# A change to a kernel

A Trainium2 kernel in raw Bass. Each change is traced through the code before it is run; then its result is given, and at the end why.

## The inputs

From the reference program:

~~~python
kernel_name = 'mk_early_fusion_d1_tok_img1024_r4_052d98'
~~~

The reference program's inputs, by name, type and shape:

~~~text
x: float32 [64, 3, 96, 96]
txt: float32 [64, 77, 256]
L0_tok_pixel_masks: float32 [4, 1, 168, 168]
L0_tok_conv_w: float32 [256, 3, 14, 14]
L0_tok_class_emb: float32 [256]
L0_tok_la_ln_q_g: float32 [256]
L0_tok_la_ln_q_b: float32 [256]
L0_tok_la_wq: float32 [256, 256]
L0_tok_la_ln_kv_g: float32 [256]
L0_tok_la_ln_kv_b: float32 [256]
L0_tok_la_wkv: float32 [256, 512]
L0_tok_la_proj_w: float32 [256, 256]
L0_tok_la_proj_b: float32 [256]
L0_tok_ga_ln_q_g: float32 [256]
L0_tok_ga_ln_q_b: float32 [256]
L0_tok_ga_wq: float32 [256, 256]
L0_tok_ga_ln_kv_g: float32 [256]
L0_tok_ga_ln_kv_b: float32 [256]
L0_tok_ga_wkv: float32 [256, 512]
L0_tok_ga_proj_w: float32 [256, 256]
L0_tok_ga_proj_b: float32 [256]
L0_tok_mod_w: float32 [256, 256]
L0_tok_mod_b: float32 [256]
L0_attn_ln_g: float32 [256]
L0_attn_ln_b: float32 [256]
L0_attn_w_qkv: float32 [256, 768]
L0_attn_b_qkv: float32 [768]
L0_attn_w_rel: float32 [16, 16]
L0_attn_w_out: float32 [256, 256]
L0_attn_b_out: float32 [256]
L0_ffn_expert_weights: float32 [2048, 2]
L0_ffn_expert_indices: int32 [2048, 2]
L0_ffn_w1_A: float32 [512, 256]
L0_ffn_w1_B: float32 [512, 1024]
L0_ffn_w2_A: float32 [512, 1024]
L0_ffn_w2_B: float32 [512, 256]
~~~

## The kernel

This version passes the check below. Parts that the changes do not touch are left out, as marked.

~~~python
from contextlib import ExitStack
import math
import numpy as np
import concourse.bass as bass
from concourse import mybir
F32, I32, U16 = mybir.dt.float32, mybir.dt.int32, mybir.dt.uint16
ALU = mybir.AluOpType
ACT = mybir.ActivationFunctionType
X = mybir.AxisListType.X
NB, CIN, IMG = 64, 3, 96
C = 256
PS, CS, WIN = 14, 3, 2
NW = CS * CS
HW = WIN * WIN
TXT, T = 77, 82
H8, DH8 = 8, 32
NH, HD = 16, 16
HG, NT = 4, 4
GW = HG * T
NE, RANK, FF, TOPK = 8, 64, 1024, 2
NTOK = 2048
NTILE = 39
# ... lines 23 to 25 left out
PCH = 128
H_LOADS = ((0, 3), (3, 6), (6, 20), (20, 30), (30, 41))
# ... lines 28 to 39 left out
def tokenizer_block(nc, ctx, S, I, R, A, L, big, pout, cout, ident_all, banks):
# ... lines 41 to 59 left out
    def sb(name, shape, dt=F32):
        return ctx.enter_context(nc.sbuf_tensor(name, shape, dt))
    wqkv, cols, mhalf = A["wqkv"], A["cols"], A["mhalf"]
    addri, entry = R["addri"], R["entry"]
    slots = R["list"].rearrange("p j -> (p j)").rearrange("(n a) -> n a", a=1)
    patches = big[0:PCH, 0:18 * 5 * 128].rearrange("p (n q t) -> p n q t", n=18, q=5)
    H = big[:, 0:NB * T // 128 * C].rearrange("p (n c) -> p n c", c=C)
    (agg, aggT, loutT, lout, wpj, wmod, gwkv, gwpj, gv, mod_row, gbv_row, cls_row, bkv_row, xn, xT, qv, sc, sx, ssum, rsum, stats, mv, rs,
     sg, sgx, sgs, sgr, sel, gaggT, wgs, bs, pe) = (L[name] for name in LATE)
    kv_half = [A["qk"][:].rearrange("p k n -> p (k n)")[:, 0:NW * 2 * C].rearrange("p (n c) -> p n c", c=2 * C), L["kv"]]
    kv = kv_half[0]
    cwT = sb("cwT", [PCH, 5, C])
# ... lines 72 to 79 stand in the diff
    gq = sb("gq", [128, C]); wg1 = sb("wg1", [128, 2, C]); wgs0 = sb("wgs0", [128, 2, H8])
    PS8 = [banks[:, k, :] for k in range(8)]
    upper = sb("upper", [128, 128]); ones = sb("r_ones", [128, 128]); steps = sb("steps", [128, NSLOT + NN])
    keep = sb("keep", [128, NE, NN])
    ei = sb("ei", [128, NN], I32); ef = sb("ef", [128, NN]); ec = sb("ec", [128, NN]); ew = sb("ew", [128, NN])
    ok = sb("ok", [128, NN])
    hit, total, upto, rank, more = (kv[:, k, 0:NE * NN].rearrange("p (e n) -> p e n", e=NE) for k in range(5))
    ntile = sb("ntile", [128, NE]); tend = sb("tend", [128, NE]); base = sb("base", [128, NE]); one8 = sb("one8", [128, NE])
# ... lines 88 to 96 left out
    def stat_of(item):
        kind, h, k = item
# ... lines 99 to 103 left out
    def sync(sp):
        sp.dma_start(cwT[:], I["conv_rows"]).then_inc(S["conv_in"], 16)
        for k, (lo, hi) in enumerate(GROUPS):
# ... lines 107 to 147 left out
        for k, (lo, hi) in enumerate(H_LOADS[:NFIRST]):
# ... lines 149 to 211 left out
    def tensor(te):
# ... lines 213 to 230 left out
        def shift_rows(k, w, cols_, dst):
# ... lines 232 to 245 left out
        def project(n):
            kind = items[n][0]
            te.wait_ge(S["xT_ready"], n + 1)
            if n >= 2:
                te.wait_ge(S["proj_read"], n - 1)
            if kind in ("kv", "q"):
                te.wait_ge(S["w_scaled"], 4)
            else:
                te.wait_ge(S["gw_scaled"], 4)
            bank = PS8[6 + n % 2]
            if kind == "lg":
                te.wait_ge(S["wgs_ready"], 2)
                for c in range(2):
                    te.matmul(bank[0:H8, C:C + 128], wgs[:, c, :], xT[:, n % 2, c, :], start=(c == 0), stop=(c == 1))
            w = {"kv": wkv, "q": wq, "gq": gwq, "lg": gwkv}[kind]
            lo = C if kind == "lg" else 0
            for c in range(2):
                mm = te.matmul(bank[:, 0:C], xT[:, n % 2, c, :], w[:, c, lo:lo + C], start=(c == 0), stop=(c == 1))
            if kind == "kv":
                h = items[n][1]
                before = [m for m in range(n % 2, n, 2) if items[m][0] == "kv" and items[m][1] == h]
                if before:
                    te.wait_ge(S["v_read"], v_count[items[before[-1]]])
                te.wait_ge(S["pe_ready"], 9 * h + 9)
                for c in range(2):
                    mm = te.matmul(PS8[n % 2][:, 0:C], xT[:, n % 2, c, :], w[:, c, C:2 * C], start=(c == 0), stop=(c == 1))
            mm.then_inc(S["proj_ps"], 1)
# ... lines 273 to 410 left out
    def scalar(act):
# ... lines 412 to 478 left out
        for n in range(11, 22):
# ... lines 480 to 482 left out
            if n == 12:
                act.wait_ge(S["bias_ps"], 1)
                for c in range(2):
                    ins = act.activation(wqkv[:, c, :], wqkv[:, c, :], ACT.Copy, scale=cols[:, 16 + c:17 + c])
# ... lines 487 to 494 left out
            if n == 17:
                act.wait_ge(S["a_w_in"], 16 * 7)
                act.wait_ge(S["a_step"], 2)
                for a in range(2):
                    for t in range(2):
                        act.activation(A["qadd"][:, a, t, :], A["qrel"][:, a, :], ACT.Identity, bias=A["bown"][:, a, t:t + 1])
                        ins = act.activation(A["kadd"][:, a, t, :], A["kt0"][:, a, :], ACT.Identity, bias=A["bown"][:, a, 2 + t:3 + t],
# ... lines 502 to 505 left out
    def vector(v):
# ... lines 507 to 518 left out
        for e in range(NE):
            ins = v.tensor_scalar(hit[:, e, :], ec[:], float(e), None, ALU.is_equal)
# ... lines 521 to 549 left out
        def chain(ins):
            chain.n += 1
            ins.then_inc(S["tk_step"], 1)
# ... lines 553 to 566 left out
        def normalise(n):
            kind, h, k = items[n]
            src = {"kv": pe[:, k, :], "q": red[:, h, :], "gq": cls[:], "lg": lout[:, h, :]}[kind]
            m = stat_of(items[n])
            v.wait_ge(S["rs_ready"], rs_count[items[n]])
            if n >= 2:
                v.wait_ge(S["xT_ps"], n - 1)
            v.tensor_scalar(xn[:, n % 2, :], src, mv[:, m, 0:1], rs[:, m:m + 1], ALU.subtract, ALU.mult).then_inc(S["xn_ready"], 1)
        def consume(n):
            kind, h, k = items[n]
            bank = PS8[6 + n % 2]
            v.wait_ge(S["proj_ps"], n + 1)
# ... lines 579 to 585 stand in the diff
                v.tensor_scalar(sg[:], bank[0:H8, C:C + 128], bs[:], None, ALU.add)
                v.tensor_tensor(gv[:], bank[:, 0:C], gbv_row[:], ALU.add).then_inc(S["proj_read"], 1)
            v.wait_ge(S["proj_read"], n + 1)
        def dots(h, k):
            part = kv_half[h]
            chain(v.tensor_tensor(part[:, k, 0:C], part[:, k, 0:C], qv[:], ALU.mult))
            chain(v.tensor_reduce(sc[:, k, :], part[:, k, 0:C].rearrange("p (h d) -> p h d", h=H8), X, ALU.add))
        def softmax_shift():
            chain(v.tensor_scalar(sc[:], sc[:], float(C) ** -0.5, None, ALU.mult))
            chain(v.tensor_reduce(sx[:], sc[:].rearrange("p n h -> p h n"), X, ALU.max))
            v.tensor_tensor(sc[:], sc[:], sx[:].unsqueeze(1).to_broadcast([128, NW, H8]), ALU.subtract).then_inc(S["sc_shifted"], 1)
# ... lines 597 to 605 left out
        def token_stats(n):
            v.wait_ge(S["h_in%d" % sum(n >= lo for lo, _ in H_LOADS[1:])], 16)
            v.bn_stats(A["stats"][:, n % 2, :], H[:, n, :]).then_inc(S["a_st"], 1)
            v.wait_ge(S["a_st"], n + 1)
            v.bn_aggr(A["mv6"][:, n, :], A["stats"][:, n % 2, :]).then_inc(S["a_mv_ready"], 1)
        def normal_stats(n):
            v.wait_ge(S["h_in%d" % sum(n >= lo for lo, _ in H_LOADS[1:])], 16)
            v.bn_stats(A["stats"][:, n % 2, :], H[:, n, :]).then_inc(S["a_st"], 1)
# ... lines 614 to 621 left out
        def read_quarter(k):
# ... lines 623 to 626 left out
            for a in range(2):
                ins = v.scalar_tensor_tensor(out=dst[:, 0, a, t, :].rearrange("p (b t) -> p b t", b=4),
# ... lines 629 to 647 left out
        def global_shift(h):
            s3 = sg[:].rearrange("p (w b) -> p w b", w=HW)
            chain(v.tensor_reduce(sgx[:], s3.rearrange("p w b -> p b w"), X, ALU.max))
            v.tensor_tensor(s3, s3, sgx[:].unsqueeze(1).to_broadcast([H8, HW, HB]), ALU.subtract).then_inc(S["sg_shifted"], 1)
        def global_divide(h):
# ... lines 653 to 656 left out
            v.tensor_tensor(s3, s3, sgr[:].unsqueeze(1).to_broadcast([H8, HW, HB]), ALU.mult).then_inc(S["sg_ready"], 1)
        def global_weigh(h):
            v.wait_ge(S["tail_ps"], 7 * h + 5)
            g3 = gv[:].rearrange("p (h d) -> p h d", h=H8)
            v.tensor_tensor(g3, g3, PS8[4][:, 0:H8].unsqueeze(2).to_broadcast([128, H8, DH8]), ALU.mult).then_inc(S["prodg_ready"], 1)
# ... lines 662 to 666 left out
        for k in range(4):
            v.tensor_copy(shiftb[:, k, :, :], shift(k).unsqueeze(2).to_broadcast([128, 2, 128])).then_inc(S["shiftb_ready"], 1)
        for n in range(9):
# ... lines 670 to 676 stand in the diff
        normalise(1)
        mean_patch(0)
        for n in range(10):
            if n + 2 < 10:
                normalise(n + 2)
# ... lines 682 to 684 left out
            if n == 8:
                v.wait_ge(S["shift_ps"], 2)
                v.tensor_copy(gbq_row[:], PS8[4][:, 0:C]).then_inc(S["shift_rows"], 1)
                v.tensor_copy(gbv_row[:], PS8[4][:, C:2 * C]).then_inc(S["shift_rows"], 1)
# ... lines 689 to 701 left out
        v.wait_ge(S["shift_rows"], 4)
# ... lines 703 to 719 left out
        for c in range(2):
            ins = v.tensor_scalar(wgs[:, c, :], wgs0[:, c, :], gain(3, c), None, ALU.mult)
        ins.then_inc(S["wgs_ready"], 1)
        mean_patch(1)
        for n in range(11, 22):
# ... lines 725 to 740 left out
            if n == 15:
# ... lines 742 to 747 left out
                for a in range(2):
                    v.tensor_scalar(A["bown"][:, a, 0:2], cols[:, 20:22], A["ownq"][:, a:a + 1], None, ALU.mult)
                    ins = v.tensor_scalar(A["bown"][:, a, 2:4], cols[:, 22:24], A["own"][:, a:a + 1], None, ALU.mult)
                ins.then_inc(S["a_step"], 1)
# ... lines 752 to 755 left out
            if n == 18:
                v.wait_ge(S["kadd_half"], 1)
                for a in range(2):
                    for t in range(2):
                        ins = v.scalar_tensor_tensor(out=A["kadd"][:, a, t, :], in0=A["kt1"][:, a, :], scalar=A["wrel"][:, a, t, 1:2],
                                                     in1=A["kadd"][:, a, t, :], op0=ALU.mult, op1=ALU.add)
                ins.then_inc(S["a_step"], 1)
# ... lines 763 to 771 left out
                    token_stats(k)
        for n in range(6, 6 + NEARLY):
# ... lines 774 to 780 stand in the diff
    taken = [0]
    def part(parts, *shape):
        size = math.prod(shape)
        a = room[0:parts, taken[0]:taken[0] + size]
        taken[0] += size
# ... lines 786 to 790 left out
    L = {"agg": part(128, C), "aggT": part(128, 2, 128), "loutT": part(128, 2, 128), "lout": part(128, 2, C),
# ... lines 792 to 800 left out
def attention_space(sb):
    QT = 4 * T
    A = {"cols": sb("cols", [128, 26]), "wqkv": sb("wqkv", [128, 2, 3 * C]), "mhalf": sb("mhalf", [128, 3]),
# ... lines 804 to 814 left out
def attention_and_experts(nc, ctx, S, I, R, A, L, W, H, pc, ident_all, out, banks, old):
    NTL = NB * T // 128
    NQ = NB // 4
    QT = 4 * T
    RH, RA, RV = 1024, 512, 3
    tiles_of = [(QT * (q + 1) - 1) // 128 for q in range(NQ)]
    turn_at = [NB * n // NTL - 9 for n in range(NTL)]
    last_of = [(128 * n + 127) // T for n in range(NTL)]
# ... lines 823 to 829 stand in the diff
    def valued(b):
        return [n for n in range(NTL) if first_of[n] == b + 1]
    def pieces(lo, size, ring):
        a = lo % ring
# ... lines 834 to 843 stand in the diff
            uses.append(("qk", 4 * ((b + 1) // 4 + 1) + (b + 1) % 4))
        uses += [(kind, 0) for kind, at in LATE_USES if at == b]
        uses += earlier[3:4]
    place = {use: k for k, use in enumerate(uses)}
    to_act = ("xT", "val", "project")
    by_act = {use: 1 + sum(u[0] in to_act for u in uses[:k]) for k, use in enumerate(uses) if use[0] in to_act}
    by_dve = {use: 1 + sum(u[0] == "qk" for u in uses[:k]) for k, use in enumerate(uses) if use[0] == "qk"}
    def sb(name, shape, dt=F32):
        return ctx.enter_context(nc.sbuf_tensor(name, shape, dt))
# ... lines 853 to 855 left out
    stats, mv, rst, xh, hT, qT, kT = A["stats"], A["mv"], A["rst"], A["xh"], A["hT"], A["qT"], A["kT"]
    vs = A["vs"]; vv = sb("vv", [T, 4, NH, 32])
# ... lines 858 to 865 stand in the diff
    psS, psQ, psO = banks[:, 0:HG, :], banks[:, HG:HG + 3, :], banks[:, HG + 3, :]
    tokens = out.rearrange("b t c -> (b t) c")
    HB = NB // 2
    fused = R["fused"].rearrange("(b t) c -> b t c", t=T)
    NF, U = FF // 128, 4
    NPAIR = (NTILE + 1) // 2
    WA, WB = W["WA"], W["WB"]
# ... lines 873 to 905 left out
    def bank(use):
        return psQ[:, place[use] % 3, :]
    def sync(sp):
        def load(b):
# ... lines 910 to 917 left out
            if LATE_END <= b < LATE_END + 2:
                k = NFIRST + b - LATE_END
                lo, hi = H_LOADS[k]
                sp.dma_start(H[:, lo:hi, :], R["fused"][128 * lo:128 * hi, :].rearrange("(n p) c -> p n c", p=128)).then_inc(S["h_in%d" % k], 16)
# ... lines 922 to 925 left out
        def turn_pair(p):
            if p < 2:
                for k in range(2):
                    sp.wait_ge(S["fx_sent%d" % k], 16 * NX // 2 * TOPK)
            elif p < 4:
                sp.wait_ge(S["pair_turned%d" % (p % 2)], turned_pairs(p - 2))
                for k in range(4):
                    sp.wait_ge(S["v_in%d" % k], 16 * v_pieces[NB - 4 + k])
            else:
                sp.wait_ge(S["f_xT_ready"], p - 1)
# ... lines 936 to 947 stand in the diff
                    lo, hi = max(128 * n, T * k), min(128 * n + 128, T * k + T)
# ... lines 949 to 962 stand in the diff
        for u in range(U):
            sp.wait_ge(S["y_sent%d" % u], 16 * len(range(u, NTILE, U)))
        rows = R["rows"][0:NTOK * TOPK, :].rearrange("(n p k) c -> p n k c", p=128, k=TOPK)
        for n in range(0, NX, 2):
            sp.dma_start(yg_two(n), rows[:, n:n + 2, :, :]).then_inc(S["yg_in%d" % (n // 2)], 16)
        for n in range(0, NX, 2):
            sp.wait_ge(S["both_added"], n // 2 + 1)
            sp.dma_start(tokens[n * 128:(n + 2) * 128, :].rearrange("(n p) c -> p n c", p=128), xg[:, n:n + 2, :]).then_inc(S["res_out"], 16)
        sp.wait_ge(S["res_out"], 16 * NX // 2)
    def gpsimd(pool):
        def weigh_windows(lo, hi):
            vals = L["kv"][:, lo:hi, C:2 * C].rearrange("p n (h d) -> p n h d", h=H8)
            pool.wait_ge(S["sc_divided"], 1)
            pool.tensor_tensor(vals, vals, L["sc"][:, lo:hi, :].unsqueeze(3).to_broadcast([128, hi - lo, H8, DH8]), ALU.mult).then_inc(S["weighed"], 1)
        def add_windows(step):
            vals = L["kv"][:, :, C:2 * C]
            pool.wait_ge(S["weighed"], 3 + step)
            if step == 0:
                ins = pool.tensor_tensor(vals[:, 0:4, :], vals[:, 0:4, :], vals[:, 4:8, :], ALU.add)
            elif step == 1:
                ins = pool.tensor_tensor(vals[:, 0:2, :], vals[:, 0:2, :], vals[:, 2:4, :], ALU.add)
            elif step == 2:
                ins = pool.tensor_tensor(vals[:, 0, :], vals[:, 0, :], vals[:, 1, :], ALU.add)
            else:
                ins = pool.tensor_tensor(L["agg"], vals[:, 0, :], vals[:, 8, :], ALU.add)
            ins.then_inc(S["weighed"], 1)
# ... lines 989 to 1007 left out
        def add_row(n):
            pool.wait_ge(S["out_row_ready"], 1)
            pool.wait_ge(S["xh_ready"], n + 1)
            pool.tensor_tensor(H[:, n, :], H[:, n, :], out_row[:], ALU.add).then_inc(S["h_rowed"], 1)
        def add_project(n):
            pool.wait_ge(S["psQ_act"], by_act["project", n])
            pool.wait_ge(S["h_rowed"], n + 1)
            pool.tensor_tensor(H[:, n, :], H[:, n, :], po[:, n % 2, :], ALU.add).then_inc(S["res_ready"], 1)
        def normalise(n):
            pool.wait_ge(S["e_mv_ready"], 2 * n + 2)
            pool.tensor_scalar(ers[:, n % 2:n % 2 + 1], emv[:, n % 2, 1:2], EPS, 1.0, ALU.add, ALU.mult).then_inc(S["e_rs"], 1)
            pool.wait_ge(S["e_rs"], 2 * n + 1)
            pool.tensor_tensor(ers[:, n % 2:n % 2 + 1], ers[:, n % 2:n % 2 + 1], mhalf[:, 0:1], ALU.pow).then_inc(S["e_rs"], 1)
            pool.wait_ge(S["e_rs"], 2 * n + 2)
            if n >= 2:
                pool.wait_ge(S["fx_ready"], n - 1)
            pool.tensor_scalar(fx[:, n % 2, :], H[:, n, :], emv[:, n % 2, 0:1], ers[:, n % 2:n % 2 + 1],
                               ALU.subtract, ALU.mult).then_inc(S["fx_normed"], 1)
        def place_rows(n, k):
            if n == 0 and k == 0:
                pool.wait_ge(S["rows_set"], 16)
            pool.wait_ge(S["fx_ready"], n + 1)
            pool.indirect_dma_start(out=R["slot_rows"], out_offset=bass.IndirectOffsetOnAxis(R["slot_of"][:, TOPK * n + k:TOPK * n + k + 1], 0),
                                    in_=planes[:, n % 2, :, :].rearrange("p k n -> p (k n)"), in_offset=None).then_inc(S["fx_sent%d" % (n % 2)], 16)
# ... lines 1032 to 1038 stand in the diff
                add_windows(0)
            if b == 7:
                add_windows(1)
# ... lines 1042 to 1047 left out
            if b == 2:
                pool.wait_ge(S["r_listed"], 16 * NN)
                pool.dma_start(R["slot_entry"][:], R["list"]).then_inc(S["r_list_in"], 16)
# ... lines 1051 to 1075 left out
    def tensor(te):
# ... lines 1077 to 1139 left out
        def turn(b, g):
            te.wait_ge(S["prob_ready"], 2 * b + g // 2 + 1)
            free(("turn", 4 * b + g))
            for s in range(4):
                mm = te.transpose(bank(("turn", 4 * b + g))[0:T, s * T:s * T + T], prob[:, b % 2, g, s, :], ident_all[0:T, 0:T])
            mm.then_inc(S["turn_done"], 1)
        def weigh(b):
            te.wait_ge(S["probT_ready"], 4 * b + 4)
# ... lines 1148 to 1169 stand in the diff
            a = 128 * n % RA
            for c in range(2):
                mm = te.matmul(bank(("project", n))[:, 0:C], attT[:, c, a:a + 128], wout[:, c, :], start=(c == 0), stop=(c == 1))
            mm.then_inc(S["project_done"], 1)
        def two_halves(use, left, right):
            free(use)
            for c in range(2):
                mm = te.matmul(bank(use)[:, 0:C], left[:, c, :], right[:, c, 0:C], start=(c == 0), stop=(c == 1))
# ... lines 1178 to 1222 left out
        def low(p):
            te.wait_ge(S["f_xT_ready"], p + 1)
            te.wait_ge(S["wa_ready"], p + 1)
            if p == 0:
                free(("low", 0))
            else:
                te.wait_ge(S["t1_ready"], p)
            if p == 1:
                te.wait_ge(S["probT_ready"], 4 * NB)
            room = bank(("low", 0)) if p == 0 else psT1
            for c in range(2):
                for h in halves(p):
                    mm = te.matmul(room[RANK * h:RANK * h + RANK, 0:128], wa[:, p % 2, h, c * RANK:c * RANK + RANK], pair_xT[:, p % 2, h, c, :],
                                   start=(c == 0), stop=(c == 1))
            mm.then_inc(S["t1_ps"], 1)
        def hidden(p):
            te.wait_ge(S["t1_ready"], p + 1)
            te.wait_ge(S["wb_ready"], p + 1)
            if p == 0:
                te.wait_ge(S["shifted"], 2 * NB)
            else:
                te.wait_ge(S["gelu_ready"], 2 * p)
            for f in range(NF):
                for h in halves(p):
                    rows = slice(RANK * h, RANK * h + RANK)
                    mm = te.matmul(psH[:, f // 4, h, f % 4 * 128:f % 4 * 128 + 128], wb[rows, p % 2, f * 128:f * 128 + 128],
                                   t1T[rows, p % 2, :], start=True, stop=True)
                if f % 4 == 3:
# ... lines 1251 to 1257 stand in the diff
                if f % 4 == 0:
                    te.wait_ge(S["gelu_ready"], 2 * p + f // 4 + 1)
                for h in halves(p):
                    mm = te.matmul(psT2[RANK * h:RANK * h + RANK, 0:128], wa[:, p % 2, h, 128 + f * RANK:128 + f * RANK + RANK], act_hT[:, h, f, :],
                                   start=(f == 0), stop=(f == NF - 1))
            mm.then_inc(S["t2_ps"], 1)
        def result(p):
            te.wait_ge(S["t2_ready"], p + 1)
            if p == 0:
                te.wait_ge(S["psQ_act"], by_act["project", NTL - 1])
            if p >= 1:
                te.wait_ge(S["y_ready"], p)
            for h in halves(p):
                rows = slice(RANK * h, RANK * h + RANK)
                mm = te.matmul(psU[:, h, 0:C], t2[rows, p % 2, :], wb[rows, p % 2, FF:FF + C], start=True, stop=True)
            mm.then_inc(S["y_ps"], 1)
        for b in range(NB):
# ... lines 1275 to 1284 left out
                xT(n)
            for n in valued(b):
# ... lines 1287 to 1294 stand in the diff
                turn(b - 1, 2)
            if b == 0:
                qk(1, 0)
            if (b + 1) // 4 + 1 < NQ:
                qk((b + 1) // 4 + 1, (b + 1) % 4)
# ... lines 1300 to 1324 stand in the diff
                low(p + 1)
            down(p)
        result(NPAIR - 1)
    def scalar(act):
        def copy_xT(n):
# ... lines 1330 to 1334 left out
            act.activation(hT[:, :, a:a + 128], bank(("xT", n))[:, 0:256].rearrange("p (c t) -> p c t", c=2),
                           ACT.Copy).then_inc(S["psQ_act"], 1)
        def copy_val(n):
            act.wait_ge(S["val_done"], n + 1)
            if n >= RV:
                for k in range(first_of[n - RV], last_of[n - RV] + 1):
# ... lines 1341 to 1357 stand in the diff
                act.wait_ge(S["res_ready"], n - 1)
            act.activation(po[:, n % 2, :], bank(("project", n))[:, 0:C], ACT.Copy).then_inc(S["psQ_act"], 1)
# ... lines 1360 to 1363 left out
        def copy_probT(b, g):
# ... lines 1365 to 1367 left out
            act.activation(probT[:, b % 2, g, :, :].rearrange("p s t -> p (s t)"), bank(("turn", 4 * b + g))[0:T, 0:4 * T],
                           ACT.Copy).then_inc(S["probT_ready"], 1)
        def split(n):
# ... lines 1371 to 1373 left out
            act.activation(planes[:, n % 2, :, :].rearrange("p (k l) n -> p k l n", l=2), fx_words[:, n % 2, :, :, :].rearrange("p k n l -> p k l n"), ACT.Copy).then_inc(S["fx_ready"], 1)
        def copy_pair(p):
            n = len(halves(p))
            act.wait_ge(S["pair_turned%d" % (p % 2)], turned_pairs(p))
            if p >= 2:
                act.wait_ge(S["t1_ps"], p - 1)
            if p == 0:
                act.wait_ge(S["tok_out0"], 16 * 5)
                act.wait_ge(S["tok_out1"], 16 * 5)
            act.activation(pair_words[:, p % 2, 0:n, :, :, :].rearrange("p h c t l -> p (h c) t l"),
                           xT_planes(p)[:, 0:n, :, :].rearrange("p h (c l) t -> p (h c) t l", l=2), ACT.Copy).then_inc(S["f_xT_ready"], 1)
        def copy_t1(p):
            act.wait_ge(S["t1_ps"], p + 1)
            if p >= 2:
                act.wait_ge(S["h_ps"], 2 * (p - 1))
            if p == 0:
                act.wait_ge(S["fx_sent0"], 16 * NX // 2 * TOPK)
                act.wait_ge(S["fx_sent1"], 16 * NX // 2 * TOPK)
            room = bank(("low", 0)) if p == 0 else psT1
            act.activation(t1T[used(p), p % 2, :], room[used(p), 0:128], ACT.Copy).then_inc(S["t1_ready"], 1)
        def gelu(p, part):
            n = len(halves(p))
            act.wait_ge(S["h_ps"], 2 * p + part + 1)
            if p >= 1:
                act.wait_ge(S["t2_ps"], p)
            act.activation(act_hT[:, 0:n, 4 * part:4 * part + 4, :], psH[:, part, 0:n, :].rearrange("p h (f t) -> p h f t", f=4),
                           ACT.Gelu).then_inc(S["gelu_ready"], 1)
        def copy_y(p):
            n = len(halves(p))
            act.wait_ge(S["y_ps"], p + 1)
            if p >= 2:
                for h in range(2):
                    act.wait_ge(S["y_sent%d" % (2 * (p % 2) + h)], 16 * (p // 2))
            act.activation(yv[:, 2 * (p % 2):2 * (p % 2) + n, :], psU[:, 0:n, 0:C], ACT.Copy).then_inc(S["y_ready"], 1)
        def late(b):
# ... lines 1409 to 1411 left out
            if b == 9:
                act.wait_ge(S["tail_ps"], 8)
                act.activation(L["aggT"], bank(("agg", 0))[:, 0:256].rearrange("p (c t) -> p c t", c=2), ACT.Copy).then_inc(S["tail_act"], 1)
            if b == 11:
                act.wait_ge(S["tail_ps"], 10)
                act.activation(L["loutT"], bank(("lout", 0))[:, 0:256].rearrange("p (c t) -> p c t", c=2), ACT.Copy).then_inc(S["tail_act"], 1)
            if b == 12:
                act.wait_ge(S["xT_ps"], 23)
                act.activation(L["xT"][:, 0, :, :], bank(("norm", 0))[:, 0:256].rearrange("p (c t) -> p c t", c=2), ACT.Copy).then_inc(S["xT_ready"], 1)
# ... lines 1421 to 1423 left out
            if b == 16:
                act.wait_ge(S["tail_ps"], 13)
                act.activation(L["gaggT"], bank(("pooled", 0))[:, 0:2 * HB].rearrange("p (c b) -> p c b", c=2), ACT.Copy).then_inc(S["tail_act"], 1)
        copy_val(0)
        for n in range(3, 6):
# ... lines 1429 to 1435 stand in the diff
                exponent(b, 0)
            for n in turned(b):
# ... lines 1438 to 1444 left out
            for n in projected(b):
                copy_project(n)
            if b >= 1:
                copy_probT(b - 1, 2)
            exponent(b, 1)
# ... lines 1450 to 1478 stand in the diff
                copy_t1(p + 1)
            copy_y(p - 1)
            if p + 2 < NPAIR:
                copy_pair(p + 2)
        copy_y(NPAIR - 1)
        for n in range(NX):
            if n % 2 == 0:
                act.wait_ge(S["yg_in%d" % (n // 2)], 16)
            act.activation(yg(n, 1), yg(n, 1), ACT.Copy,
                           scale=R["weight"][:, 2 * n + 1:2 * n + 2]).then_inc(S["second_weighed"], 1)
    def vector(v):
        def normal_stats(n):
            if n >= 4:
                v.wait_ge(S["xh_ready"], n - 3)
            v.wait_ge(S["h_in%d" % sum(n >= lo for lo, _ in H_LOADS[1:])], 16)
            v.bn_stats(stats[:, n % 2, :], H[:, n, :]).then_inc(S["a_st"], 1)
            v.wait_ge(S["a_st"], n + 1)
            v.bn_aggr(mv[:, n % 4, :], stats[:, n % 2, :]).then_inc(S["a_mv_ready"], 1)
        def read_qk(q, j):
# ... lines 1498 to 1501 left out
            for a in range(2):
                ins = v.scalar_tensor_tensor(out=dst[:, q % 2, a, t, :].rearrange("p (b t) -> p b t", b=4),
# ... lines 1504 to 1506 left out
            ins.then_inc(S["psQ_dve"], 1)
        def shift(b, half):
# ... lines 1509 to 1514 left out
            v.tensor_tensor(prob[:, b % 2, 2 * half:2 * half + 2, :, :], s4,
                            mx[:, half, :, :].unsqueeze(3).to_broadcast([T, 2, 4, T]), ALU.subtract).then_inc(S["shifted"], 1)
        def expert_stats(n):
            v.wait_ge(S["res_ready"], n + 1)
            if n >= 2:
                v.wait_ge(S["fx_normed"], n - 1)
# ... lines 1521 to 1533 stand in the diff
            if p >= 2:
                v.wait_ge(S["t2_ps"], p - 1)
            for h, e in enumerate(owners):
                ins = v.tensor_copy(wa[:, p % 2, h, :], WA[:, bass.ds(e, 1), :].rearrange("p a c -> p (a c)"))
            ins.then_inc(S["wa_ready"], 1)
        def own_wb(p, owners):
            if p >= 2:
                v.wait_ge(S["y_ps"], p - 1)
            for h, e in enumerate(owners):
                for part in range(2):
                    ins = v.tensor_copy(wb[RANK * h:RANK * h + RANK, p % 2, 640 * part:640 * part + 640],
                                        WB[RANK * part:RANK * part + RANK, bass.ds(e, 1), :].rearrange("p a c -> p (a c)"))
            ins.then_inc(S["wb_ready"], 1)
        def copy_t2(p):
            v.wait_ge(S["t2_ps"], p + 1)
            if p >= 2:
                v.wait_ge(S["y_ps"], p - 1)
            if p == 0:
                v.wait_ge(S["fx_sent0"], 16 * NX // 2 * TOPK)
                v.wait_ge(S["fx_sent1"], 16 * NX // 2 * TOPK)
            v.tensor_copy(t2[used(p), p % 2, :], psT2[used(p), 0:128]).then_inc(S["t2_ready"], 1)
        def own_step(ins):
            own_step.n += 1
            ins.then_inc(S["late_step"], 1)
            v.wait_ge(S["late_step"], own_step.n)
        own_step.n = 0
        def late(b):
# ... lines 1561 to 1564 left out
                    own_step(v.tensor_tensor(kvb[:, k, 0:C], kvb[:, k, 0:C], L["qv"], ALU.mult))
# ... lines 1566 to 1584 left out
            if b == 12:
                v.wait_ge(S["tail_ps"], 11)
                v.tensor_tensor(pc[:, 1, :], bank(("patch", 0))[:, 0:C], L["mod_row"], ALU.add).then_inc(S["pout_ready"], 1)
            if b == 13:
                v.wait_ge(S["proj_ps"], 23)
                own_step(v.tensor_scalar(sg, bank(("logits", 0))[0:H8, C:C + 128], L["bs"], None, ALU.add))
                v.tensor_tensor(gv, bank(("logits", 0))[:, 0:C], L["gbv_row"], ALU.add).then_inc(S["proj_read"], 1)
                own_step(v.tensor_reduce(L["sgx"], s3.rearrange("p w b -> p b w"), X, ALU.max))
                v.tensor_tensor(s3, s3, L["sgx"].unsqueeze(1).to_broadcast([H8, HW, HB]), ALU.subtract).then_inc(S["sg_shifted"], 1)
            if b == 14:
# ... lines 1595 to 1597 left out
                v.tensor_tensor(s3, s3, L["sgr"].unsqueeze(1).to_broadcast([H8, HW, HB]), ALU.mult).then_inc(S["sg_ready"], 1)
            if b == 15:
                g3 = gv.rearrange("p (h d) -> p h d", h=H8)
                v.wait_ge(S["tail_ps"], 12)
                v.wait_ge(S["proj_read"], 23)
                v.tensor_tensor(g3, g3, bank(("shares", 0))[:, 0:H8].unsqueeze(2).to_broadcast([128, H8, DH8]), ALU.mult).then_inc(S["prodg_ready"], 1)
            if b == 17:
                v.wait_ge(S["tail_ps"], 14)
                v.tensor_tensor(pc[0:HB, 3, :], bank(("class", 0))[0:HB, 0:C], L["cls_row"], ALU.add).then_inc(S["cout_ready"], 1)
        early = [n for n in range(NTL) if turn_at[n] - 2 < 0]
        owners = {}
        for b in range(NB):
            if b == NB - 1:
                v.wait_ge(S["f_w_in"], 32 * NE)
# ... lines 1612 to 1619 stand in the diff
            if b == 0:
                late(0)
                read_qk(1, 0)
            if (b + 1) // 4 + 1 < NQ:
                read_qk((b + 1) // 4 + 1, (b + 1) % 4)
            if b > 0:
                late(b)
# ... lines 1627 to 1642 stand in the diff
            copy_t2(p)
        for n in range(0, NX, 2):
            v.wait_ge(S["yg_in%d" % (n // 2)], 16)
            for k in range(n, n + 2):
                v.scalar_tensor_tensor(out=xg[:, k, :], in0=yg(k, 0), scalar=R["weight"][:, 2 * k:2 * k + 1],
# ... lines 1648 to 1652 left out
def shape_constants():
# ... lines 1654 to 1659 left out
    for a in range(2):
        for g in range(HG):
            mine, lo = 32 * g + HD * a, 32 * g + HD * (1 - a)
# ... lines 1663 to 1690 left out
def relative_rows(w_rel):
    half = HD // 2
    laid = np.zeros((128, 2, 2, 2), np.float32)
    for a in range(2):
        for g in range(HG):
            for k in range(2):
                lo = 32 * g + HD * (1 - a) + half * k
                for t in range(2):
                    for par in range(2):
                        laid[lo:lo + half, a, t, par] = w_rel[par::2, 8 * t + 2 * g + a]
    return laid
def build(nc, I, out):
    with ExitStack() as ctx:
        S = Semaphores(nc, ctx)
# ... lines 1705 to 1710 stand in the diff
             "weight": ctx.enter_context(nc.sbuf_tensor("entry_weight", [128, NTOK // 128 * TOPK], F32)),
             "tile_expert": ctx.enter_context(nc.sbuf_tensor("tile_expert", [128, NSLOT], I32)),
# ... lines 1713 to 1716 left out
        with ExitStack() as front:
            def sb(name, shape, dt=F32):
                return front.enter_context(nc.sbuf_tensor(name, shape, dt))
            A = attention_space(sb)
            big = front.enter_context(nc.sbuf_tensor("big", [128, 18 * 5 * 128], F32))
            H = big[:, 0:NB * T // 128 * C].rearrange("p (n c) -> p n c", c=C)
# ... lines 1723 to 1725 left out
            L = late_space(room, big)
            banks = front.enter_context(nc.psum_tensor("banks", [128, 8, 512], F32))
            first, old = tokenizer_block(nc, front, S, I, R, A, L, big, pout, cout, ident_all, banks)
# ... lines 1729 to 1752 left out
def kernel(**inputs):
# ... lines 1754 to 1757 left out
    def give(name, a):
        a = np.ascontiguousarray(a)
        arrays["in_" + name] = a
        I[name] = nc.dram_tensor("in_" + name, a.shape, mybir.dt.from_np(a.dtype), kind="ExternalInput").ap()
# ... lines 1762 to 1782 left out
~~~

## The check

Each version is built for the chip and then run in the instruction-level simulator with its race detector on. The run must end, and the outputs must be finite and agree with the reference within bounds. A version can fail by a data race, a semaphore race, a deadlock, NaN or inf, wrong values, a read of memory that it has not written, or a refusal by the build. The simulator fills memory that was never written with NaN and refuses most reads of bytes that still belong to an earlier tile.

## Change 1, to the kernel above

~~~diff
--- before.py
+++ after.py
@@ -72,8 +72,9 @@
     red = sb("red", [128, 2, C])
     wq = sb("wq", [128, 2, C]); wkv = sb("wkv", [128, 2, 2 * C])
     gwq = sb("gwq", [128, 2, C])
-    shiftb = sb("shiftb", [128, 4, 2, 128])
-    bq_row = sb("bq_row", [128, C])
+    early = sb("early", [128, 4 * 4 * T])
+    shiftb = early[:, 0:1024].rearrange("p (k c n) -> p k c n", k=4, c=2)
+    bq_row = early[:, 1024:1024 + C]
     gbq_row = sb("gbq_row", [128, C])
     pj_row = sb("pj_row", [128, C]); gpj_row = sb("gpj_row", [HB, C])
     cls = sb("cls", [128, C])
@@ -579,7 +580,7 @@
             if kind == "kv":
                 v.tensor_tensor(kv_half[h][:, k, 0:C], bank[:, 0:C], bkv_row[:, 0:C], ALU.add).then_inc(S["proj_read"], 1)
             elif kind == "q":
-                v.tensor_tensor(qv[:], bank[:, 0:C], bq_row[:], ALU.add).then_inc(S["proj_read"], 1)
+                v.tensor_tensor(qv[:], bank[:, 0:C], bq_row, ALU.add).then_inc(S["proj_read"], 1)
             elif kind == "gq":
                 v.tensor_tensor(gq[:], bank[:, 0:C], gbq_row[:], ALU.add).then_inc(S["proj_read"], 1)
             else:
@@ -670,7 +671,7 @@
             patch_stats(n)
             if n == 6:
                 v.wait_ge(S["shift_ps"], 1)
-                v.tensor_copy(bq_row[:], PS8[4][:, 0:C]).then_inc(S["shift_rows"], 1)
+                v.tensor_copy(bq_row, PS8[4][:, 0:C]).then_inc(S["shift_rows"], 1)
                 v.tensor_copy(bkv_row[:], PS8[5][:, :]).then_inc(S["shift_rows"], 1)
         v.wait_ge(S["shift_rows"], 2)
         normalise(0)
@@ -774,7 +775,7 @@
             normal_stats(n)
         for k in range(4):
             read_quarter(k)
-    return (sync, gpsimd, tensor, scalar, vector), {"cwT": cwT, "wq": wq, "wkv": wkv, "gwq": gwq}
+    return (sync, gpsimd, tensor, scalar, vector), {"early": early, "cwT": cwT, "wq": wq, "wkv": wkv, "gwq": gwq}
 LATE = ("agg", "aggT", "loutT", "lout", "wpj", "wmod", "gwkv", "gwpj", "gv", "mod_row", "gbv_row", "cls_row", "bkv_row", "xn", "xT", "qv",
         "sc", "sx", "ssum", "rsum", "stats", "mv", "rs", "sg", "sgx", "sgs", "sgr", "sel", "gaggT", "wgs", "bs", "pe")
 def late_space(room, big):
@@ -823,7 +824,7 @@
     def turned(b):
         return [n for n in range(NTL) if turn_at[n] == b]
     def projected(b):
-        return [n for n in range(NTL) if last_of[n] == b - 3]
+        return [n for n in range(NTL) if last_of[n] == b - 6]
     first_of = [128 * n // T for n in range(NTL)]
     tiles_under = [range(T * b // 128, (T * b + T - 1) // 128 + 1) for b in range(NB)]
     v_pieces = [sum(len(tiles_under[k]) for k in range(b % 4, b + 1, 4)) for b in range(NB)]
@@ -834,10 +835,11 @@
         first = min(size, ring - a)
         return [(a, 0, first)] + ([(0, first, size - first)] if first < size else [])
     uses = [("xT", n) for n in range(3)] + [("qk", j) for j in range(4)] + [("val", 0)] + [("xT", n) for n in range(3, 6)]
-    for b in range(NB + 3):
+    for b in range(NB + 6):
         earlier = [("turn", 4 * (b - 1) + g) for g in range(HG)] if 0 <= b - 1 < NB else []
         uses += earlier[0:1] + [("xT", n) for n in turned(b)]
         uses += [("val", n) for n in valued(b)]
+        uses += [("spare", 0)] if NTL - 2 in projected(b) else []
         uses += earlier[1:2] + [("project", n) for n in projected(b)] + ([("low", 0)] if b == NB else []) + earlier[2:3]
         uses += [("qk", 4)] if b == 0 else []
         if (b + 1) // 4 + 1 < NQ:
@@ -858,8 +860,9 @@
     mx = sb("mx", [T, 2, 2, 4])
     prob_all = sb("prob", [128, 2 * HG * 4 * T])
     prob = prob_all[0:T, :].rearrange("p (r g s t) -> p r g s t", r=2, g=HG, s=4); probT = sb("probT", [T, 2, HG, 4, T])
-    oT = sb("oT", [128, 4, T]); att = sb("att", [T, NH, HD])
-    attT = old["wkv"]; rden = sb("rden", [T, NH, 1])
+    SLOTS, PIECE = 4, T // 2
+    sums = old["early"][:].rearrange("p (n c) -> p n c", n=SLOTS); den = sb("den", [4 * NH // 2, 2, PIECE]); share = sb("share", [128, 2, 2 * T])
+    attT = old["wkv"]
     po = old["gwq"]
     NX, NN = NTOK // 128, NTOK // 128 * TOPK
     fx = old["wq"]; est = sb("e_stats", [128, 6]); emv = sb("e_mv", [128, 2, 2]); ers = sb("e_rs", [128, 2])
@@ -936,12 +939,34 @@
             for h in halves(p):
                 j = 2 * p + h
                 sp.dma_start_transpose(xT_planes(p)[:, h, :, :], R["slot_rows"][128 * j:128 * j + 128, :]).then_inc(S["pair_turned%d" % (p % 2)], 16)
-        for b in range(-1, NB + 4):
-            if b in (NB - 8, NB - 6):
-                turn_pair((b - NB + 8) // 2)
-            if b == NB - 1:
-                turn_pair(2)
-                turn_pair(3)
+        def gather_den(b):
+            sp.wait_ge(S["sums_copied"], b + 1)
+            sp.dma_start(den[:, b % 2, :], sums[HD:128:32, b % SLOTS, :].rearrange("g (p i) -> g p i", i=PIECE)).then_inc(S["den_in%d" % (b % 2)], 16)
+        def send_shares(b):
+            sp.wait_ge(S["rden_ready"], b + 1)
+            if b >= 2:
+                sp.wait_ge(S["share_in%d" % (b % 2)], 16 * (b // 2))
+            sp.dma_start(R["shares"][b % 2, :].rearrange("(p i) -> p i", i=PIECE), den[:, b % 2, :]).then_inc(S["rden_out%d" % (b % 2)], 16)
+        def pack(lo, hi):
+            for g in range(HG):
+                sp.dma_start(sums[32 * g + HD:32 * g + 32, lo % SLOTS:hi % SLOTS + 1, 0:2 * T],
+                             sums[32 * g:32 * g + HD, lo % SLOTS:hi % SLOTS + 1, 2 * T:4 * T]).then_inc(S["packed%d" % (lo // 2 % 2)], 16)
+        def spread_shares(b):
+            sp.wait_ge(S["rden_out%d" % (b % 2)], 16 * (b // 2 + 1))
+            if b >= 2:
+                sp.wait_ge(S["attT_ready"], b - 1)
+            sp.dma_start(share[:, b % 2, :], R["shares"][b % 2, :].rearrange("(k i) -> k i", i=2 * T).unsqueeze(1).to_broadcast([8, HD, 2 * T])
+                         ).then_inc(S["share_in%d" % (b % 2)], 16)
+        def store(n):
+            sp.wait_ge(S["res_ready"], n + 1)
+            if n >= NX + 4:
+                sp.wait_ge(S["res_sent%d" % (n % 4)], 16 * (R["sent"](n) - 1))
+            sp.dma_start(tokens[128 * n:128 * n + 128, :], H[:, n, :]).then_inc(S["res_sent%d" % (n % 4)], 16)
+        for b in range(-1, NB):
+            if b >= 4:
+                spread_shares(b - 4)
+            if b >= 2:
+                gather_den(b - 2)
             for n in valued(b):
                 sp.wait_ge(S["psQ_act"], by_act["val", n])
                 for k in range(first_of[n], last_of[n] + 1):
@@ -949,14 +974,37 @@
                     if k >= 4:
                         sp.wait_ge(S["weigh_done"], k - 3)
                     sp.dma_start(vv[lo - T * k:hi - T * k, k % 4, :, :], vs[lo - 128 * n:hi - 128 * n, n % RV, :, :]).then_inc(S["v_in%d" % (k % 4)], 16)
+            if b >= 3:
+                send_shares(b - 3)
+                if b % 2 == 0:
+                    pack(b - 4, b - 3)
             load(b)
             for n in projected(b - 1):
                 if n >= NX:
-                    sp.wait_ge(S["res_ready"], n + 1)
-                    if n >= NX + 4:
-                        sp.wait_ge(S["res_sent%d" % (n % 4)], 16 * (R["sent"](n) - 1))
-                    sp.dma_start(tokens[128 * n:128 * n + 128, :], H[:, n, :]).then_inc(S["res_sent%d" % (n % 4)], 16)
-        for p in range(4, NPAIR):
+                    store(n)
+            if b in (NB - 8, NB - 6, NB - 2, NB - 1):
+                turn_pair((NB - 8, NB - 6, NB - 2, NB - 1).index(b))
+        spread_shares(NB - 4)
+        send_shares(NB - 3)
+        pack(NB - 4, NB - 3)
+        for n in projected(NB - 1):
+            store(n)
+        gather_den(NB - 2)
+        spread_shares(NB - 3)
+        send_shares(NB - 2)
+        pack(NB - 2, NB - 2)
+        gather_den(NB - 1)
+        spread_shares(NB - 2)
+        sp.wait_ge(S["packed1"], 64 * (NB // 4))
+        send_shares(NB - 1)
+        pack(NB - 1, NB - 1)
+        spread_shares(NB - 1)
+        turn_pair(4)
+        for n in range(NTL - 4, NTL - 1):
+            store(n)
+        turn_pair(5)
+        store(NTL - 1)
+        for p in range(6, NPAIR):
             turn_pair(p)
         for n in range(NB * T // 128 - 4, NB * T // 128):
             sp.wait_ge(S["res_sent%d" % (n % 4)], 16 * R["sent"](n))
@@ -1032,7 +1080,7 @@
         early = [n for n in range(NTL) if turn_at[n] - 1 < 0]
         for n in early[6:]:
             prepare(n)
-        for b in range(NB + 4):
+        for b in range(NB + 7):
             if b in (3, 4, 5):
                 weigh_windows(3 * (b - 3), 3 * (b - 3) + 3)
             if b == 6:
@@ -1148,22 +1196,14 @@
             te.wait_ge(S["v_in%d" % (b % 4)], 16 * v_pieces[b])
             if b == 0:
                 te.wait_ge(S["proj_read"], 22)
-            te.wait_ge(S["attT_ready"], b)
-            for h in range(NH):
-                k, s = h % 4, h // 4
-                mm = te.matmul(psO[32 * k:32 * k + 32, s * T:s * T + T], vv[:, b % 4, h, :],
-                               probT[:, b % 2, h % 8 // 2, 2 * (h // 8) + h % 2, :], start=True, stop=True, tile_position=(0, 32 * k))
+            te.wait_ge(S["sums_copied"], b)
+            for t in range(2):
+                for a in range(2):
+                    for g in range(HG):
+                        lo = 2 * T * a + T * t
+                        mm = te.matmul(psO[32 * g:32 * g + 32, lo:lo + T], vv[:, b % 4, 8 * t + 2 * g + a, :],
+                                       probT[:, b % 2, g, 2 * t + a, :], start=True, stop=True, tile_position=(0, 32 * g))
             mm.then_inc(S["weigh_done"], 1)
-        def turn_back(b):
-            te.wait_ge(S["oT_ready"], b + 1)
-            for s in range(4):
-                mm = te.transpose(psO[0:T, s * 128:s * 128 + 128], oT[:, s, :], ident_all[:])
-            mm.then_inc(S["back_done"], 1)
-        def turn_att(b):
-            te.wait_ge(S["att_ready"], b + 1)
-            for c in range(2):
-                mm = te.transpose(psO[:, c * T:c * T + T], att[:, 8 * c:8 * c + 8, :].rearrange("p h d -> p (h d)"), ident_all[0:T, 0:T])
-            mm.then_inc(S["attT_ps"], 1)
         def project(n):
             te.wait_ge(S["attT_ready"], last_of[n] + 1)
             free(("project", n))
@@ -1251,7 +1291,7 @@
                     mm.then_inc(S["h_ps"], 1)
         def down(p):
             if p == 0:
-                te.wait_ge(S["attT_ready"], NB)
+                te.wait_ge(S["sums_copied"], NB)
             else:
                 te.wait_ge(S["t2_ready"], p)
             for f in range(NF):
@@ -1287,8 +1327,6 @@
                 val(n)
             if b >= 1:
                 turn(b - 1, 1)
-            if b >= 2:
-                turn_back(b - 2)
             for n in projected(b):
                 project(n)
             if b >= 1:
@@ -1300,25 +1338,25 @@
             late(b)
             if b >= 1:
                 turn(b - 1, 3)
-            if b >= 2:
-                turn_att(b - 2)
         weigh(NB - 2)
         turn(NB - 1, 0)
         turn(NB - 1, 1)
-        turn_back(NB - 2)
         low(0)
         turn(NB - 1, 2)
         turn(NB - 1, 3)
-        turn_att(NB - 2)
         hidden(0)
         weigh(NB - 1)
         low(1)
-        turn_back(NB - 1)
+        project(NTL - 4)
+        project(NTL - 3)
+        down(0)
+        hidden(1)
+        low(2)
+        down(1)
         project(NTL - 2)
-        turn_att(NB - 1)
         project(NTL - 1)
-        down(0)
-        for p in range(1, NPAIR):
+        result(0)
+        for p in range(2, NPAIR):
             hidden(p)
             result(p - 1)
             if p + 1 < NPAIR:
@@ -1341,17 +1379,11 @@
                     act.wait_ge(S["v_in%d" % (k % 4)], 16 * v_pieces[k])
             act.activation(vs[:, n % RV, :, 0:HD], bank(("val", n))[:, 0:C].rearrange("p (h d) -> p h d", h=NH),
                            ACT.Copy).then_inc(S["psQ_act"], 1)
-        def copy_oT(b):
+        def copy_sums(b):
             act.wait_ge(S["weigh_done"], b + 1)
-            act.activation(oT[:].rearrange("p s t -> p (s t)"), psO[:, 0:4 * T], ACT.Copy).then_inc(S["oT_ready"], 1)
-        def copy_attT(b):
-            act.wait_ge(S["attT_ps"], b + 1)
-            done = (T * b + T - RA + 127) // 128
-            if done > 0:
-                act.wait_ge(S["project_done"], done)
-            for a, lo, size in pieces(T * b, T, RA):
-                ins = act.activation(attT[:, :, a:a + size], psO[:, 0:2 * T].rearrange("p (c t) -> p c t", c=2)[:, :, lo:lo + size], ACT.Copy)
-            ins.then_inc(S["attT_ready"], 1)
+            if b >= SLOTS:
+                act.wait_ge(S["attT_ready"], b - SLOTS + 1)
+            act.activation(sums[:, b % SLOTS, :], psO[:, 0:4 * T], ACT.Copy).then_inc(S["sums_copied"], 1)
         def copy_project(n):
             act.wait_ge(S["project_done"], n + 1)
             if n >= 2:
@@ -1429,7 +1461,7 @@
             copy_xT(n)
         for b in range(NB):
             if b >= 2:
-                copy_oT(b - 2)
+                copy_sums(b - 2)
             if b >= 1:
                 copy_probT(b - 1, 0)
             if b == 0:
@@ -1450,29 +1482,32 @@
             late(b)
             if b >= 1:
                 copy_probT(b - 1, 3)
-            if b >= 2:
-                copy_attT(b - 2)
             for n in projected(b - 5):
                 if n < NX:
                     split(n)
             if b in (NB - 4, NB - 2):
                 copy_pair((b - NB + 4) // 2)
-        copy_oT(NB - 2)
+        copy_sums(NB - 2)
         copy_probT(NB - 1, 0)
         copy_probT(NB - 1, 1)
         copy_t1(0)
         copy_probT(NB - 1, 2)
         copy_probT(NB - 1, 3)
-        copy_attT(NB - 2)
         gelu(0, 0)
-        copy_oT(NB - 1)
+        copy_sums(NB - 1)
         gelu(0, 1)
         copy_t1(1)
+        copy_project(NTL - 4)
+        copy_project(NTL - 3)
+        copy_pair(2)
+        gelu(1, 0)
+        gelu(1, 1)
+        copy_t1(2)
+        copy_pair(3)
         copy_project(NTL - 2)
-        copy_attT(NB - 1)
         copy_project(NTL - 1)
-        copy_pair(2)
-        for p in range(1, NPAIR):
+        copy_y(0)
+        for p in range(2, NPAIR):
             gelu(p, 0)
             gelu(p, 1)
             if p + 1 < NPAIR:
@@ -1521,13 +1556,19 @@
             v.bn_stats(est[:], H[:, n, :]).then_inc(S["e_mv_ready"], 1)
             v.wait_ge(S["e_mv_ready"], 2 * n + 1)
             v.bn_aggr(emv[:, n % 2, :], est[:]).then_inc(S["e_mv_ready"], 1)
-        def normalise(b):
-            v.wait_ge(S["back_done"], b + 1)
-            v.wait_ge(S["attT_ps"], b)
-            o3 = psO[0:T, :].rearrange("p (h e) -> p h e", h=NH)
-            v.reciprocal(rden[:], o3[:, :, HD:HD + 1]).then_inc(S["rden_ready"], 1)
-            v.wait_ge(S["rden_ready"], b + 1)
-            v.tensor_tensor(att[:], o3[:, :, 0:HD], rden[:].to_broadcast([T, NH, HD]), ALU.mult).then_inc(S["att_ready"], 1)
+        def invert(b):
+            v.wait_ge(S["den_in%d" % (b % 2)], 16 * (b // 2 + 1))
+            v.reciprocal(den[:, b % 2, :], den[:, b % 2, :]).then_inc(S["rden_ready"], 1)
+        def divide(b):
+            v.wait_ge(S["share_in%d" % (b % 2)], 16 * (b // 2 + 1))
+            v.wait_ge(S["packed%d" % (b // 2 % 2)], 64 * (b // 4 + 1 + (b == NB - 1)))
+            done = (T * b + T - RA + 127) // 128
+            if done > 0:
+                v.wait_ge(S["project_done"], done)
+            for a, lo, size in pieces(T * b, T, RA):
+                ins = v.tensor_tensor(attT[:, :, a:a + size], sums[:, b % SLOTS, 0:2 * T].rearrange("p (c t) -> p c t", c=2)[:, :, lo:lo + size],
+                                      share[:, b % 2, :].rearrange("p (c t) -> p c t", c=2)[:, :, lo:lo + size], ALU.mult)
+            ins.then_inc(S["attT_ready"], 1)
         def experts(p):
             return [v.value_load(texp[0:1, 2 * p + h:2 * p + h + 1], min_val=0, max_val=NE - 1) for h in halves(p)]
         def own_wa(p, owners):
@@ -1612,8 +1653,10 @@
                 owners[0] = experts(0)
             shift(b, 0)
             shift(b, 1)
-            if b >= 2:
-                normalise(b - 2)
+            if b >= 3:
+                invert(b - 3)
+            if b >= 5:
+                divide(b - 5)
             for n in turned(b + 2):
                 if n not in early:
                     normal_stats(n)
@@ -1627,16 +1670,28 @@
             for n in projected(b - 2):
                 if n < NX:
                     expert_stats(n)
+        invert(NB - 3)
         own_wa(0, owners[0])
         owners[1] = experts(1)
-        normalise(NB - 2)
+        divide(NB - 5)
         own_wb(0, owners[0])
+        divide(NB - 4)
         own_wa(1, owners[1])
-        normalise(NB - 1)
-        for p in range(NPAIR):
+        invert(NB - 2)
+        divide(NB - 3)
+        owners[2] = experts(2)
+        own_wb(1, owners[1])
+        invert(NB - 1)
+        copy_t2(0)
+        divide(NB - 2)
+        own_wa(2, owners[2])
+        owners[3] = experts(3)
+        copy_t2(1)
+        divide(NB - 1)
+        own_wb(2, owners[2])
+        for p in range(2, NPAIR):
             if p + 1 < NPAIR:
-                if p >= 1:
-                    own_wa(p + 1, owners[p + 1])
+                own_wa(p + 1, owners[p + 1])
                 if p + 2 < NPAIR:
                     owners[p + 2] = experts(p + 2)
                 own_wb(p + 1, owners[p + 1])
@@ -1705,6 +1760,7 @@
         ident_all = ctx.enter_context(nc.sbuf_tensor("ident_all", [128, 128], F32))
         R = {"list": nc.dram_tensor("slot_list", (128, NSLOT), I32, kind="Internal").ap(),
              "rows": nc.dram_tensor("entry_rows", (NTOK * TOPK + NSLOT * 128, C), F32, kind="Internal").ap(),
+             "shares": nc.dram_tensor("shares", (2, NH * T), F32, kind="Internal").ap(),
              "slot_rows": nc.dram_tensor("slot_rows", (NTILE * 128, 2 * C), U16, kind="Internal").ap(),
              "sent": lambda n: n // 4 - NTOK // 128 // 4 + 1,
              "fused": nc.dram_tensor("fused_rows", (NB * T, C), F32, kind="Internal").ap(),
~~~

### Trace

1. Hunks in order.
- Tokenizer: `shiftb` and `bq_row` become slices of `early` [128, 1312]; two `[:]` dropped; `early` returned in `old`.
- `projected(b)`: `last_of[n] == b - 6`, was `b - 3`.
- `uses`: range `NB + 6`, plus one `("spare", 0)` entry.
- Buffers: `oT`, `att`, `rden` go; `sums` (4 slots, on `early`), `den` [32, 2, 41], `share` [128, 2, 164] come.
- Sync: `gather_den`, `send_shares`, `pack`, `spread_shares`, `store`; new tail. Semaphores `sums_copied`, `den_in*`, `rden_out*`, `share_in*`, `packed*`.
- Pool: range `NB + 7`.
- Tensor: `weigh` relaid in psO, both turn-backs removed, `down(0)` wait changed, new tail.
- Scalar: `copy_sums` replaces `copy_oT` and `copy_attT`; new tail.
- Vector: `invert` and `divide` replace `normalise`; new tail.
- DRAM `shares` (2, 1312).

2. Space. `early` is 5248 bytes against 4096 + 1024 before, +128. Attention drops 1312 + 1024 + 64 = 2400 and adds 328 + 1312 = 1640. The net is a drop, and the total cannot be formed. `shiftb` fills columns 0 to 1023 and `bq_row` 1024 to 1279, so they are disjoint. In the printed lines the reader of `bq_row` is the tokenizer's `q` item; in SBUF the late items printed in attention read only `L`. The lines that join the two blocks are left out.

3. Layout. Does the new psO map reach the right channel? Head 8t+2g+a goes to partitions 32g to 32g+31, columns 164a+82t+i. Values lie in rows 0 to 15, the denominator in row 16. `pack` moves a=1 values to rows 32g+16+d, columns 0:164. Then partition 32g+16a+d, half t is channel 128t+32g+16a+d, equal to 16·head+d. The layout holds.

4. Shares. `sums[16:128:32]` gives 4 rows of 328, cut into 8 pieces of 41: 32 rows of `den`. Written flat, the order is (g, a, t, i). The spread reads 8 rows of 164, row 2g+a, each repeated 16 times, landing on partition 32g+16a+d. This matches step 3. The partition stride is in dim 0 and the other steps stay inside the row, which is what the Trainium skill's DMA page asks. A repeated source is allowed there.

5. Can `pack` overwrite row 16 before it is gathered? `pack(b-4, b-3)` follows `send_shares(b-3)`, which waits `rden_ready >= b-2`; `invert` waits `den_in`. Both denominators have landed. For the last pair: `pack(62, 62)` follows send(62), and `gather_den(63)` reads slot 3 while pack writes slot 2. Closed.

6. Counts of `packed*`, 64 per pack. packed0: lo = 0, 4, ..., 60, 16 packs. packed1: 2, 6, ..., 58 is 15, then 62, then 63, 17 in all. divide(0) waits 64, divide(62) waits 1024, divide(63) waits 64·17 = 1088. Could the last pack fill divide(62)'s count? `sp.wait_ge(S["packed1"], 64 * (NB // 4))` precedes it. In the middle, pack(4,5) needs copy_sums(5), which waits `attT_ready >= 2`, after divide(1) has passed packed0. No mixing.

7. Double buffers, since SP issue order does not order completion.
- `den`: gather_den(j) follows spread_shares(j-2), which waited `rden_out` of j-2. In the tail, spread(60) precedes gather(62) and spread(61) precedes gather(63).
- DRAM `shares`: send(b) waits `share_in >= 16*(b//2)`, the spread of b-2. spread(b) waits the matching `rden_out`.
- `share`: spread(b) waits `attT_ready >= b-1`, divide(b-2) finished; this also keeps `share_in` to one DMA in flight.
- `sums`: copy_sums(b) waits `attT_ready >= b-3`, divide(b-4), which itself waited for the share and pack chains.
- psO: `weigh(b)` waits `sums_copied >= b`, and `down(0)` waits 64. The removed readers went with their waits.

8. divide(b) waits `project_done >= ceil((82b+82-512)/128)`. At b=5 that is 0; at b=6, 62/128 gives 1, tile 0, read by te at iteration 7. divide(6) is at 11. Fine.

9. Steady cycle at b=20. Scalar copy_sums(18) waits attT_ready 15, divide(14), vector iteration 19. It needs spread(14) at sync 18 and pack(14,15) at sync 18. That pack needs invert(15), vector 18, and gather_den(15), sync 17. Every edge points to an earlier iteration. `projected(20)` needs attT_ready 15, the same divide. `send_shares(17)` at sync 20 stands before `load(20)` and needs invert(17), after shift(20). The loop starts at b = -1 and calls `load(-1)`; the body of `load` is partly left out.

10. Bank order. last_of for tiles 36 to 40 is 57, 59, 60, 62, 63, so projected at 63, 65, 66, 68, 69. `uses` ends low, turn 2, turn 3, 37, 38, spare, 39, 40; te issues exactly that sequence. With low at ring position 0: turn 2 is 1, turn 3 is 2, 37 is 0, 38 is 1, spare 2, 39 is 0, 40 is 1. Formerly 39 and 40 followed turn 3 at 0 and 1, after low(1) had used psT1, so psT1 was position 2. The spare keeps 39 and 40 off it after low(2).

11. Is psT1 a fixed bank? Low's absolute place falls by 2, since 37 projects precede it instead of 39. A fixed index would then collide with project 38 or 40. The definition is left out. The spare makes sense only for a definition that follows `place`, so nothing printed shows a fault. `by_act` skips "spare", and free(39) and free(40) look back to 37 and 38.

12. Tail. Vector: invert(61), own_wa(0), divide(59), own_wb(0), divide(60), own_wa(1), invert(62), divide(61), own_wb(1), invert(63), copy_t2(0), divide(62), own_wa(2), copy_t2(1), divide(63), own_wb(2).
- Te project(37) needs attT_ready 60 and project(38) 61, both before copy_t2(0) wants down(0). No cycle.
- invert(63) needs gather_den(63), which needs copy_sums(63). Scalar reaches it after gelu(0,0); hidden(0) needs own_wb(0), already issued. weigh(63) precedes.
- low(2) needs wa_ready 3, after divide(62); spread(62) needs attT_ready 61. Fine. copy_pair(2) precedes gelu(1,0), giving f_xT_ready 3.
- down(1) needs t2_ready 1. project(40) needs divide(63), whose spread needs attT_ready 62.
- own_wb(2) waits y_ps 1: result(0) follows project(40). No loop back.
- turn_pair(4) needs f_xT_ready 3 and turn_pair(5) 4, given before copy_project(39).

13. Stores. Loop b=63 stores 35, the tail 36, then 37 to 39, then 40. Each waits `res_ready >= n+1`. Pool range 70 reaches 69, where tile 40 lies, as 67 reached 66 before.

14. Engines. `divide` takes two SBUF inputs that both start at partition 0; the Trainium skill's VectorE page asks for one starting quadrant. `invert` uses 32 partitions of SBUF. Every matmul in `weigh` has start and stop, so cleared bits lose no partial sum.

15. Weighing. The riskiest new access is `pack` overwriting row 16 of `sums`, closed by `sp.wait_ge(S["rden_ready"], b + 1)` in `send_shares`. What remains open is psT1's bank and `load`, in left-out lines. The forecast is a pass.

Verdict before the run: it passes the check (chance of passing: 77 in 100).

### Result

The version passed the check. It also gave the right result on a Trainium2 chip.

## Why change 1 passed

A near version deadlocked:

~~~text
DeadlockException: Deadlock detected!
simulate(): machine quiescent with 5 timeline(s) still parked — deadlock:
  Core 0: SP waits for an instruction of its own.
  Core 0: SP is stuck at I-1109 (DMACopy, kernel.py:964): res_sent0 (Sem147) is 80 and must be >= 96. SP I-1109 (DMACopy, kernel.py:964) would add 16, but SP is stuck at it.
  Core 0: DVE is stuck at I-13057 (EventSemaphore, just before kernel.py:1593): t2_ps (Sem239) is 5 and must be >= 6. PE I-7827 (Matmult, kernel.py:1299) would add 1, but comes 21 instructions after I-7804, where PE is stuck; 14 more instructions would add to it.
[cut]
~~~

From that version to this one:

~~~diff
--- before.py
+++ after.py
@@ -988,4 +988,6 @@
         send_shares(NB - 3)
         pack(NB - 4, NB - 3)
+        for n in projected(NB - 1):
+            store(n)
         gather_den(NB - 2)
         spread_shares(NB - 3)
~~~

The easiest place to break is the hand-unrolled tail of stores on SP. With `last_of[n] == b - 6`, tiles 36 to 40 (`last_of` 57, 59, 60, 62, 63) fall at 63, 65, 66, 68 and 69. The SP loop ends at b = 63 and stores `projected(b - 1)`, so its last tile is 35. Tile 36 is stored only by `for n in projected(NB - 1): store(n)`; 37 to 39 and 40 follow.

The rule is in the code: `store(n)` waits for `16 * (R["sent"](n) - 1)` on `res_sent` of n % 4. For tile 40 `sent` is 7, so the wait is 96, met by tiles 16, 20, 24, 28, 32 and 36. The near version lacks those two lines, so five stores leave 80. The message says exactly that: `res_sent0` "is 80 and must be >= 96", SP stuck at its own DMA, which alone would add 16. The numbers identify this as tile 40's store. `turn_pair(6)` and later stand behind it on SP, which likely explains DVE lacking a sixth `t2_ps`, with PE parked earlier.

The new share chain holds too: `send_shares` waits for `rden_ready` before `pack` overwrites row 16, and the `packed1` wait keeps the last two packs' counts apart.

The trace in hindsight. The forecast was right. Step 13 decided it: it placed tile 36 in the tail and listed every store through 40. It named only the `res_ready` wait, though, and never counted `res_sent`, where the near version broke.

Step 13 is false in "Pool range 70 reaches 69" and "as 67 reached 66 before": `NB + 7` is 71 and reaches 70; `NB + 4` was 68 and reached 67. Tile 40, in `projected(69)`, is added at Pool iteration 70, so it is still covered. Step 9's "Every edge points to an earlier iteration" is too strong: `send_shares(15)`, just before `pack(14, 15)` at sync 18, waits for `invert(15)` at vector 18, the same iteration. That is harmless, since `invert(15)` itself waits only on the gather issued at sync 17.

The recounts in steps 2, 6, 10 and 12 hold. Step 11 on the bank of `psT1` and step 9 on `load` rested on left-out lines; the pass shows no fault from either in this program, without showing those lines.

To carry over. When a change delays a per-tile stage and unrolls the loop's tail by hand, list every tile index across loop and tail exactly once, and recount each ring semaphore whose wait assumes that all earlier tiles of the ring were sent.
